# A change to a kernel

A Trainium2 kernel in raw Bass. Each change is traced through the code before it is run; then its result is given, and at the end why.

## The kernel

This version passes the check below.

~~~python
from contextlib import ExitStack
import numpy as np
import concourse.bass as bass
from concourse import mybir
F32 = mybir.dt.float32
F32R = mybir.dt.float32r
I32 = mybir.dt.int32
ALU = mybir.AluOpType
ACT = mybir.ActivationFunctionType
P = 128
FIELDS = 40
E = 32
PER = P // E
GROUPS = FIELDS // PER
NB = 256
TILES = NB // P
HALF = 2
QUADS = 4
UNITS = []
for _c in range(GROUPS):
    _n = PER * (_c + 1) - (1 if _c else 0)
    UNITS += [(_c, list(range(_s, min(_s + 4, _n)))) for _s in range(0, _n, 4)]
NU = len(UNITS)
UNIT_END = [sum(1 for c, _ in UNITS if c <= g) for g in range(GROUPS)]
BATCHES = (NU + 1) // 2
Z_SLOTS = E // PER
Z_BANKS = -(-BATCHES // Z_SLOTS)
ROW_SLOTS = 5
assert NU % 2 == 1 and GROUPS % 2 == 0 and GROUPS % ROW_SLOTS == 0 and Z_BANKS % 2 == 0
LEAD = 5
W_TILES = sum(PER * (c + 1) for c in range(GROUPS))
DENSE_AT = 16
def tile_of(c, i):
    return PER * c * (c + 1) // 2 + i
def steps_of(last):
    steps, pending = [], []
    def red(b):
        steps.extend(pending)
        pending.clear()
        steps.append(("red", b))
        if b % Z_SLOTS == Z_SLOTS - 1 or b == BATCHES - 1:
            pending.append(("layer1", b // Z_SLOTS))
    n = 0
    for c in range(GROUPS):
        count = UNIT_END[c] - n
        for at in range(count):
            if at == max(0, count - LEAD) and not (last and c == GROUPS - 1):
                steps.append(("turn", c + 1))
            steps.append(("gen", n))
            if n >= 3 and n % 2:
                red((n - 3) // 2)
            n += 1
    red(BATCHES - 2)
    red(BATCHES - 1)
    return steps + pending + [("layer2", 0), ("layer3", 0)]
def tower_kernel(nc, ids, tables, w_lay, w1_lay, b1, w2, b2, w3, dense_t, ident_in, select_in, out):
    batch = ids.shape[0]
    chunks = batch // NB
    H1, H2 = w2.shape
    M1, M2 = H1 // P, H2 // P
    KB = 2 * Z_BANKS
    PIECE = 10 * P
    pieces = W_TILES * P // PIECE
    GATHER = 16 * PER * TILES
    STACK = 16 * PER * QUADS
    MISC = 2 * GROUPS + M2 + 1
    ids_v = ids.rearrange("(k t p) f -> k p t f", t=TILES, p=P)
    out_v = out.rearrange("(k b) o -> k o b", b=NB)
    dense_v = dense_t.rearrange("d (k b) -> k d b", b=NB)
    with ExitStack() as ctx:
        def sb(name, shape, dt=F32):
            return ctx.enter_context(nc.sbuf_tensor(name, shape, dt))
        def ps(name, shape):
            return ctx.enter_context(nc.psum_tensor(name, shape, F32))
        def sem(name):
            return ctx.enter_context(nc.semaphore(name))
        w_stack = sb("w_stack", [P, W_TILES * P], F32R)
        v_stack = sb("v_stack", [P, FIELDS, NB], F32R)
        idx = sb("idx", [P, TILES, FIELDS], I32)
        rows = sb("rows", [P, ROW_SLOTS, TILES, P])
        e_t = sb("e_t", [P, 2, NB])
        parts = sb("parts", [P, 2, 2, NB], F32R)
        prod = sb("prod", [P, 3, 4 * NB])
        w1_sb = sb("w1_sb", [P, KB, H1])
        w2_sb = sb("w2_sb", [P, M1, H2])
        w3_sb = sb("w3_sb", [P, M2])
        b1_sb = sb("b1_sb", [P, M1])
        b2_sb = sb("b2_sb", [P, M2])
        ident = sb("ident", [P, P])
        select = sb("select", [P, Z_SLOTS, E])
        y_sb = sb("y_sb", [1, NB])
        late = sb("late", [P, 2 * PIECE])
        z_sb = late[:, 0:4 * NB].rearrange("p (s b) -> p s b", s=2)
        h1_sb = late[:, 4 * NB:(4 + M1) * NB].rearrange("p (m b) -> p m b", m=M1)
        h2_sb = late[:, (4 + M1) * NB:(4 + M1 + M2) * NB].rearrange("p (m b) -> p m b", m=M2)
        t_ps = ps("t_ps", [P, 2, 4 * NB])
        z_ps = ps("z_ps", [P, HALF * NB])
        h1_ps = ps("h1_ps", [P, M1, NB])
        misc_ps = ps("misc_ps", [P, 2 * NB])
        w_loaded = [sem(f"w_loaded{b}") for b in range(2)]
        w_rounded = sem("w_rounded")
        w_split = sem("w_split")
        consts = sem("consts")
        idx_loaded = [sem(f"idx_loaded{c}") for c in range(GROUPS)]
        gathered = [sem(f"gathered{c}") for c in range(GROUPS)]
        group_begun = sem("group_begun")
        turned = sem("turned")
        misc_read = sem("misc_read")
        split_done = sem("split_done")
        stacked = [sem(f"stacked{c}") for c in range(GROUPS)]
        gen_done = sem("gen_done")
        mult_done = sem("mult_done")
        red_done = sem("red_done")
        z_read = sem("z_read")
        dense_loaded = sem("dense_loaded")
        layer1_done = sem("layer1_done")
        h1_ready = sem("h1_ready")
        layer2_done = sem("layer2_done")
        layer3_done = sem("layer3_done")
        stored = sem("stored")
        CONSTS = 16 * 7
        block = ctx.enter_context(nc.Block())
        def per_chunk(eng, body):
            with eng.Fori(0, chunks - 1) as k:
                body(k, False)
            body(chunks - 1, True)
        @block.sync
        def _(sp):
            for c in range(GROUPS):
                fs = slice(PER * c, PER * c + PER)
                sp.dma_start(idx[:, :, fs], ids_v[0, :, :, fs]).then_inc(idx_loaded[c], 16)
            with sp.Fori(0, pieces // 2) as n:
                for b in range(2):
                    sp.wait_ge(w_split, 2 * n + b - 1 if b else 2 * n)
                    for q in range(QUADS):
                        sp.dma_start(late[E * q:E * q + E, b * PIECE:(b + 1) * PIECE],
                                     w_lay[:, bass.ds((2 * n + b) * PIECE, PIECE)]).then_inc(w_loaded[b], 16)
            def body(k, last):
                for c in range(GROUPS):
                    if c == 0:
                        sp.wait_ge(gen_done, k * NU)
                    sp.wait_ge(split_done, k * GROUPS + c + 1)
                    for a in range(PER):
                        for q in range(QUADS):
                            sp.dma_start(v_stack[E * q:E * q + E, PER * c + a, :].bitcast(F32),
                                         parts[E * a:E * a + E, c % 2, q % 2, :].bitcast(F32)).then_inc(stacked[c], 16)
                    if not last:
                        sp.wait_ge(gathered[c], (k + 1) * GATHER)
                        fs = slice(PER * c, PER * c + PER)
                        sp.dma_start(idx[:, :, fs], ids_v[k + 1, :, :, fs]).then_inc(idx_loaded[c], 16)
            per_chunk(sp, body)
        @block.gpsimd
        def _(pool):
            def body(k, first):
                for c in range(GROUPS):
                    pool.wait_ge(idx_loaded[c], (k + 1) * 16)
                    if not first or c >= ROW_SLOTS:
                        pool.wait_ge(turned, k * GROUPS + c + 1 - ROW_SLOTS)
                    pool.sem_inc(group_begun, 1)
                    for f in range(PER * c, PER * c + PER):
                        for t in range(TILES):
                            pool.indirect_dma_start(
                                out=rows[:, c % ROW_SLOTS, t, E * (f % PER):E * (f % PER) + E], out_offset=None,
                                in_=tables[f],
                                in_offset=bass.IndirectOffsetOnAxis(ap=idx[:, t, f:f + 1], axis=0),
                            ).then_inc(gathered[c], 16)
            body(0, True)
            with pool.Fori(1, chunks) as k:
                body(k, False)
        @block.scalar
        def _(act):
            act.dma_start(ident[:, :], ident_in).then_inc(consts, 16)
            act.dma_start(select[:, :, :], select_in).then_inc(consts, 16)
            act.dma_start(b1_sb[:, :], b1).then_inc(consts, 16)
            act.dma_start(b2_sb[:, :], b2).then_inc(consts, 16)
            act.dma_start(w3_sb[:, :], w3).then_inc(consts, 16)
            act.dma_start(w2_sb[:, :, :], w2.rearrange("(m p) n -> p m n", p=P)).then_inc(consts, 16)
            act.dma_start(w1_sb[:, :, :], w1_lay).then_inc(consts, 16)
            with act.Fori(0, pieces // 2) as n:
                for b in range(2):
                    act.wait_ge(w_loaded[b], (n + 1) * 16 * QUADS)
                    nc.scalar.copy(w_stack[:, bass.ds((2 * n + b) * PIECE, PIECE)],
                                   late[:, b * PIECE:(b + 1) * PIECE]).then_inc(w_rounded, 1)
            act.wait_ge(consts, CONSTS)
            def turn(k, c):
                at = c % GROUPS
                act.wait_ge(turned, k * GROUPS + c + 1)
                if c >= 2:
                    act.wait_ge(stacked[c - 2], (k + 1) * STACK)
                elif c == 1:
                    act.wait_ge(stacked[GROUPS - 1], k * STACK)
                if c >= 1:
                    act.wait_ge(mult_done, k * NU + (UNIT_END[c - 2] if c >= 2 else 0))
                nc.scalar.copy(parts[:, at % 2, 0, :], misc_ps[:, 0:NB]).then_inc(misc_read, 1)
                nc.scalar.copy(e_t[:, at % 2, :], misc_ps[:, 0:NB]).then_inc(misc_read, 1)
            def body(k, last):
                short = 2 if last else 0
                for kind, n in steps_of(last):
                    if kind == "turn":
                        turn(k, n)
                    elif kind == "red" and (n % Z_SLOTS == Z_SLOTS - 1 or n == BATCHES - 1):
                        zb = n // Z_SLOTS
                        act.wait_ge(red_done, k * NU + min(2 * n + 2, NU))
                        act.wait_ge(layer1_done, k * Z_BANKS + max(0, zb - 1))
                        if zb == 0:
                            act.wait_ge(w_split, pieces)
                        nc.scalar.copy(z_sb[:, zb % 2, :], z_ps[:, :]).then_inc(z_read, 1)
                        if zb == Z_BANKS - 1:
                            act.wait_ge(z_read, k * Z_BANKS + zb + 1)
                            act.dma_start(z_sb[DENSE_AT:DENSE_AT + dense_t.shape[0], zb % 2, NB:2 * NB],
                                          dense_v[k]).then_inc(dense_loaded, 16)
                    elif kind == "layer2":
                        act.wait_ge(layer1_done, (k + 1) * Z_BANKS)
                        for m in range(M1):
                            nc.scalar.activation(h1_sb[:, m, :], h1_ps[:, m, :], ACT.Relu,
                                                 bias=b1_sb[:, m:m + 1]).then_inc(h1_ready, 1)
                        act.wait_ge(layer2_done, k + 1)
                        for m in range(M2):
                            nc.scalar.activation(h2_sb[:, m, :], misc_ps[:, m * NB:(m + 1) * NB], ACT.Relu,
                                                 bias=b2_sb[:, m:m + 1]).then_inc(misc_read, 1)
                    elif kind == "layer3":
                        act.wait_ge(layer3_done, k + 1)
                        act.wait_ge(stored, k * 16)
                        nc.scalar.copy(y_sb[:, :], misc_ps[0:1, 0:NB]).then_inc(misc_read, 1)
                        act.wait_ge(misc_read, (k + 1) * MISC + 2 - short)
                        act.dma_start(out_v[k], y_sb[:, :]).then_inc(stored, 16)
            turn(0, 0)
            per_chunk(act, body)
            act.wait_ge(stored, chunks * 16)
        @block.vector
        def _(dve):
            with dve.Fori(0, pieces // 2) as n:
                for b in range(2):
                    dve.wait_ge(w_rounded, 2 * n + b + 1)
                    w_low = w_stack[P // 2:P, bass.ds((2 * n + b) * PIECE, PIECE)]
                    nc.vector.tensor_tensor(w_low, late[P // 2:P, b * PIECE:(b + 1) * PIECE],
                                            w_low.bitcast(F32), ALU.subtract).then_inc(w_split, 1)
            def lower_part(k, c):
                at = c % GROUPS
                dve.wait_ge(misc_read, k * MISC + 2 * c + 2)
                nc.vector.tensor_tensor(parts[:, at % 2, 1, :], e_t[:, at % 2, :],
                                        parts[:, at % 2, 0, :].bitcast(F32), ALU.subtract).then_inc(split_done, 1)
            def body(k, last):
                due = None
                for kind, n in steps_of(last):
                    if kind == "turn":
                        due = n
                    elif kind == "gen":
                        c, fields = UNITS[n]
                        cols = len(fields) * NB
                        dve.wait_ge(gen_done, k * NU + n + 1)
                        dve.wait_ge(red_done, k * NU + max(0, n - 2))
                        nc.vector.tensor_tensor(
                            prod[:, n % 3, 0:cols].rearrange("p (i b) -> p i b", b=NB),
                            t_ps[:, n % 2, 0:cols].rearrange("p (i b) -> p i b", b=NB),
                            e_t[:, c % 2, :].unsqueeze(1).broadcast_to([P, len(fields), NB]),
                            ALU.mult).then_inc(mult_done, 1)
                        if due is not None:
                            lower_part(k, due)
                            due = None
            lower_part(0, 0)
            per_chunk(dve, body)
        @block.tensor
        def _(pe):
            pe.wait_ge(consts, CONSTS)
            def turn(k, c):
                at = c % GROUPS
                pe.wait_ge(gathered[at], (k + (2 if c == GROUPS else 1)) * GATHER)
                if c >= 1:
                    pe.wait_ge(misc_read, k * MISC + 2 * c)
                for t in range(TILES):
                    mm = nc.tensor.transpose(misc_ps[:, t * P:(t + 1) * P], rows[:, at % ROW_SLOTS, t, :], ident[:, :])
                mm.then_inc(turned, 1)
            def body(k, last):
                short = 2 if last else 0
                for kind, n in steps_of(last):
                    if kind == "turn":
                        turn(k, n)
                    elif kind == "gen":
                        c, fields = UNITS[n]
                        if n == 0 or UNITS[n - 1][0] != c:
                            pe.wait_ge(stacked[c], (k + 1) * STACK)
                        pe.wait_ge(mult_done, k * NU + max(0, n - 1))
                        for a, i in enumerate(fields):
                            at = tile_of(c, i) * P
                            mm = nc.tensor.matmul(t_ps[:, n % 2, a * NB:(a + 1) * NB], w_stack[:, at:at + P],
                                                  v_stack[:, i, :], start=True, stop=True)
                        mm.then_inc(gen_done, 1)
                    elif kind == "red":
                        zb = n // Z_SLOTS
                        if n % Z_SLOTS == 0:
                            pe.wait_ge(z_read, k * Z_BANKS + zb)
                        units = range(2 * n, min(2 * n + 2, NU))
                        pe.wait_ge(mult_done, k * NU + units[-1] + 1)
                        for q in range(2 * len(units)):
                            u = units[q // 2]
                            cols = min(HALF * NB, len(UNITS[u][1]) * NB - (q % 2) * HALF * NB)
                            at = (q % 2) * HALF * NB
                            closes = n % Z_SLOTS == Z_SLOTS - 1 or n == BATCHES - (1 if q < 2 else 2)
                            mm = nc.tensor.matmul(z_ps[E * q:E * q + E, 0:cols], select[:, n % Z_SLOTS, :],
                                                  prod[:, u % 3, at:at + cols],
                                                  start=(n % Z_SLOTS == 0), stop=closes)
                            if q % 2:
                                mm.then_inc(red_done, 1)
                    elif kind == "layer1":
                        zb = n
                        pe.wait_ge(z_read, k * Z_BANKS + zb + 1)
                        for half in range(2):
                            kb = 2 * zb + half
                            if kb == KB - 1:
                                pe.wait_ge(dense_loaded, (k + 1) * 16)
                            for m in range(M1):
                                mm = nc.tensor.matmul(h1_ps[:, m, :], w1_sb[:, kb, m * P:(m + 1) * P],
                                                      z_sb[:, zb % 2, half * NB:(half + 1) * NB],
                                                      start=(kb == 0 and m % 2 == 0), stop=(kb == KB - 1),
                                                      skip_group_check=True)
                        mm.then_inc(layer1_done, 1)
                    elif kind == "layer2":
                        pe.wait_ge(misc_read, k * MISC + 2 * GROUPS + 2 - short)
                        pe.wait_ge(h1_ready, (k + 1) * M1)
                        for m in range(M2):
                            for j in range(M1):
                                mm = nc.tensor.matmul(misc_ps[:, m * NB:(m + 1) * NB],
                                                      w2_sb[:, j, m * P:(m + 1) * P], h1_sb[:, j, :],
                                                      start=(j == 0), stop=(j == M1 - 1))
                        mm.then_inc(layer2_done, 1)
                    elif kind == "layer3":
                        pe.wait_ge(misc_read, k * MISC + 2 * GROUPS + 2 - short + M2)
                        for j in range(M2):
                            mm = nc.tensor.matmul(misc_ps[0:1, 0:NB], w3_sb[:, j:j + 1], h2_sb[:, j, :],
                                                  start=(j == 0), stop=(j == M2 - 1))
                        mm.then_inc(layer3_done, 1)
            turn(0, 0)
            pe.wait_ge(w_split, pieces)
            per_chunk(pe, body)
def kernel(**inputs):
    import concourse.bacc as bacc
    from concourse.bass_utils import run_bass_kernel_spmd
    nc = bacc.Bacc("TRN2", target_bir_lowering=False, num_devices=1)
    arrays = {}
    def give(name, a):
        a = np.ascontiguousarray(a)
        arrays[name] = a
        return nc.dram_tensor(name, a.shape, mybir.dt.from_np(a.dtype), kind="ExternalInput").ap()
    def pair(i, j):
        return i * FIELDS - i * (i + 1) // 2 + j - i - 1
    def columns(name):
        return np.asarray(inputs[name]).reshape(-1, P).T
    w = np.asarray(inputs["L0_rec_W"])
    w_lay = np.zeros((E, W_TILES, PER, E), w.dtype)
    w_top1 = np.asarray(inputs["W_top1"])
    w1_lay = np.zeros((P, 2 * Z_BANKS, w_top1.shape[1]), w_top1.dtype)
    for n, (c, fields) in enumerate(UNITS):
        for a, i in enumerate(fields):
            batch, q = n // 2, 2 * (n % 2) + a // HALF
            for jj in range(PER):
                j = PER * c + jj
                if j > i:
                    w_lay[:, tile_of(c, i), jj, :] = w[pair(i, j)]
                    row = E * q + PER * (batch % Z_SLOTS) + jj
                    w1_lay[row, 2 * (batch // Z_SLOTS) + a % HALF] = w_top1[pair(i, j)]
    pairs = w.shape[0]
    w1_lay[DENSE_AT:DENSE_AT + w_top1.shape[0] - pairs, -1] = w_top1[pairs:]
    select = np.zeros((P, Z_SLOTS, E), np.float32)
    for s in range(Z_SLOTS):
        for p in range(P):
            select[p, s, PER * s + p // E] = 1.0
    ids = give("ids", inputs["ids"])
    tables = [give(f"tbl_{f}", inputs[f"tbl_{f}"]) for f in range(FIELDS)]
    args = [
        give("w_lay", w_lay.reshape(E, -1)), give("w1_lay", w1_lay), give("b1_lay", columns("b_top1")),
        give("W_top2", inputs["W_top2"]), give("b2_lay", columns("b_top2")), give("w3_lay", columns("W_top3")),
        give("dense_t", np.asarray(inputs["dense_ctx"]).T), give("ident_lay", np.eye(P, dtype=np.float32)),
        give("select_lay", select),
    ]
    batch = inputs["ids"].shape[0]
    out = nc.dram_tensor("y", (batch, 1), F32, kind="ExternalOutput").ap()
    tower_kernel(nc, ids, tables, *args, out)
    r = run_bass_kernel_spmd(nc, [arrays], core_ids=[0])
    return r.results[0]["y"]
~~~

## The check

Each version is built for the chip and then run in the instruction-level simulator with its race detector on. The run must end, and the outputs must be finite and agree with the reference within bounds. A version can fail by a data race, a semaphore race, a deadlock, NaN or inf, wrong values, a read of memory that it has not written, or a refusal by the build. The simulator fills memory that was never written with NaN and refuses most reads of bytes that still belong to an earlier tile.

## Change 1, to the kernel above

~~~diff
--- before.py
+++ after.py
@@ -26,33 +26,45 @@
 Z_SLOTS = E // PER
 Z_BANKS = -(-BATCHES // Z_SLOTS)
 ROW_SLOTS = 5
+UNIT_START = [0] + UNIT_END[:-1]
+LEAD = 8
+AHEAD = sum(1 for u in UNIT_START if u < LEAD)
+E_SLOTS = 5
+H2_TILES = 2
+TAIL = [("layer1", Z_BANKS - 1), ("layer2", 0), ("layer3", 0)]
+TAIL_AT = [2, 4, 6]
+assert AHEAD < E_SLOTS and GROUPS % E_SLOTS == 0
 assert NU % 2 == 1 and GROUPS % 2 == 0 and GROUPS % ROW_SLOTS == 0 and Z_BANKS % 2 == 0
-LEAD = 5
 W_TILES = sum(PER * (c + 1) for c in range(GROUPS))
 DENSE_AT = 16
 def tile_of(c, i):
     return PER * c * (c + 1) // 2 + i
-def steps_of(last):
+def steps_of(first, last):
+    turns = {}
+    for g in range(AHEAD, GROUPS + (0 if last else AHEAD)):
+        start = UNIT_START[g] if g < GROUPS else NU + UNIT_START[g - GROUPS]
+        turns.setdefault(start - LEAD, []).append(("turn", g))
+    tails = {} if first else dict(zip(TAIL_AT, TAIL))
     steps, pending = [], []
     def red(b):
         steps.extend(pending)
         pending.clear()
         steps.append(("red", b))
-        if b % Z_SLOTS == Z_SLOTS - 1 or b == BATCHES - 1:
+        if b % Z_SLOTS == Z_SLOTS - 1 and b != BATCHES - 1:
             pending.append(("layer1", b // Z_SLOTS))
-    n = 0
-    for c in range(GROUPS):
-        count = UNIT_END[c] - n
-        for at in range(count):
-            if at == max(0, count - LEAD) and not (last and c == GROUPS - 1):
-                steps.append(("turn", c + 1))
-            steps.append(("gen", n))
-            if n >= 3 and n % 2:
-                red((n - 3) // 2)
-            n += 1
+    for n in range(NU):
+        steps += turns.get(n, [])
+        steps.append(("gen", n))
+        if n >= 3 and n % 2:
+            red((n - 3) // 2)
+        if n in tails:
+            steps.append(tails[n])
     red(BATCHES - 2)
     red(BATCHES - 1)
-    return steps + pending + [("layer2", 0), ("layer3", 0)]
+    return steps
+def misc_reads(steps, until):
+    each = {"turn": 2, "layer2": H2_TILES, "layer3": 1}
+    return sum(each.get(kind, 0) for kind, _ in steps[:steps.index(until)])
 def tower_kernel(nc, ids, tables, w_lay, w1_lay, b1, w2, b2, w3, dense_t, ident_in, select_in, out):
     batch = ids.shape[0]
     chunks = batch // NB
@@ -62,8 +74,11 @@
     PIECE = 10 * P
     pieces = W_TILES * P // PIECE
     GATHER = 16 * PER * TILES
-    STACK = 16 * PER * QUADS
+    STACK = 16 * QUADS
     MISC = 2 * GROUPS + M2 + 1
+    assert M2 == H2_TILES
+    spread = nc.dram_tensor("spread", [GROUPS, P, 2, NB], F32, kind="Internal").ap()
+    spread_v = spread.rearrange("s (a e) h b -> s e a h b", e=E)
     ids_v = ids.rearrange("(k t p) f -> k p t f", t=TILES, p=P)
     out_v = out.rearrange("(k b) o -> k o b", b=NB)
     dense_v = dense_t.rearrange("d (k b) -> k d b", b=NB)
@@ -75,10 +90,10 @@
         def sem(name):
             return ctx.enter_context(nc.semaphore(name))
         w_stack = sb("w_stack", [P, W_TILES * P], F32R)
-        v_stack = sb("v_stack", [P, FIELDS, NB], F32R)
+        v_stack = sb("v_stack", [P, FIELDS - 1, NB], F32R)
         idx = sb("idx", [P, TILES, FIELDS], I32)
         rows = sb("rows", [P, ROW_SLOTS, TILES, P])
-        e_t = sb("e_t", [P, 2, NB])
+        e_t = sb("e_t", [P, E_SLOTS, NB])
         parts = sb("parts", [P, 2, 2, NB], F32R)
         prod = sb("prod", [P, 3, 4 * NB])
         w1_sb = sb("w1_sb", [P, KB, H1])
@@ -88,10 +103,10 @@
         b2_sb = sb("b2_sb", [P, M2])
         ident = sb("ident", [P, P])
         select = sb("select", [P, Z_SLOTS, E])
-        y_sb = sb("y_sb", [1, NB])
         late = sb("late", [P, 2 * PIECE])
         z_sb = late[:, 0:4 * NB].rearrange("p (s b) -> p s b", s=2)
         h1_sb = late[:, 4 * NB:(4 + M1) * NB].rearrange("p (m b) -> p m b", m=M1)
+        y_sb = h1_sb[0:1, 0, :]
         h2_sb = late[:, (4 + M1) * NB:(4 + M1 + M2) * NB].rearrange("p (m b) -> p m b", m=M2)
         t_ps = ps("t_ps", [P, 2, 4 * NB])
         z_ps = ps("z_ps", [P, HALF * NB])
@@ -107,6 +122,8 @@
         turned = sem("turned")
         misc_read = sem("misc_read")
         split_done = sem("split_done")
+        spread_out = [sem(f"spread_out{b}") for b in range(2)]
+        loads_begun = sem("loads_begun")
         stacked = [sem(f"stacked{c}") for c in range(GROUPS)]
         gen_done = sem("gen_done")
         mult_done = sem("mult_done")
@@ -121,33 +138,55 @@
         CONSTS = 16 * 7
         block = ctx.enter_context(nc.Block())
         def per_chunk(eng, body):
-            with eng.Fori(0, chunks - 1) as k:
-                body(k, False)
-            body(chunks - 1, True)
+            body(0, steps_of(True, False))
+            with eng.Fori(1, chunks - 1) as k:
+                body(k, steps_of(False, False))
+            body(chunks - 1, steps_of(False, True))
+        def misc_start(k):
+            return 2 * AHEAD if isinstance(k, int) and k == 0 else k * MISC + 2 * AHEAD - M2 - 1
+        def after(eng, semaphore, count):
+            if not (isinstance(count, int) and count <= 0):
+                eng.wait_ge(semaphore, count)
         @block.sync
         def _(sp):
             for c in range(GROUPS):
                 fs = slice(PER * c, PER * c + PER)
                 sp.dma_start(idx[:, :, fs], ids_v[0, :, :, fs]).then_inc(idx_loaded[c], 16)
-            with sp.Fori(0, pieces // 2) as n:
+            def load_pieces(n):
                 for b in range(2):
-                    sp.wait_ge(w_split, 2 * n + b - 1 if b else 2 * n)
+                    after(sp, w_split, 2 * n + b - 1)
                     for q in range(QUADS):
                         sp.dma_start(late[E * q:E * q + E, b * PIECE:(b + 1) * PIECE],
                                      w_lay[:, bass.ds((2 * n + b) * PIECE, PIECE)]).then_inc(w_loaded[b], 16)
-            def body(k, last):
-                for c in range(GROUPS):
-                    if c == 0:
-                        sp.wait_ge(gen_done, k * NU)
-                    sp.wait_ge(split_done, k * GROUPS + c + 1)
-                    for a in range(PER):
-                        for q in range(QUADS):
-                            sp.dma_start(v_stack[E * q:E * q + E, PER * c + a, :].bitcast(F32),
-                                         parts[E * a:E * a + E, c % 2, q % 2, :].bitcast(F32)).then_inc(stacked[c], 16)
-                    if not last:
-                        sp.wait_ge(gathered[c], (k + 1) * GATHER)
-                        fs = slice(PER * c, PER * c + PER)
-                        sp.dma_start(idx[:, :, fs], ids_v[k + 1, :, :, fs]).then_inc(idx_loaded[c], 16)
+            load_pieces(0)
+            with sp.Fori(1, pieces // 2) as n:
+                load_pieces(n)
+            def store(k, g):
+                sp.wait_ge(split_done, k * GROUPS + g + 1)
+                sp.dma_start(spread[g % GROUPS], parts[:, g % 2, :, :].bitcast(F32)).then_inc(spread_out[g % 2], 16)
+            def load(k, c, last):
+                sp.wait_ge(spread_out[c % 2], (k * (GROUPS // 2) + c // 2 + 1) * 16)
+                used = min(PER, FIELDS - 1 - PER * c)
+                for q in range(QUADS):
+                    sp.dma_start(v_stack[E * q:E * q + E, PER * c:PER * c + used, :].bitcast(F32),
+                                 spread_v[c, :, 0:used, q % 2, :]).then_inc(stacked[c], 16)
+                if not last:
+                    sp.wait_ge(gathered[c], (k + 1) * GATHER)
+                    fs = slice(PER * c, PER * c + PER)
+                    sp.dma_start(idx[:, :, fs], ids_v[k + 1, :, :, fs]).then_inc(idx_loaded[c], 16)
+            def body(k, steps):
+                last = ("turn", GROUPS) not in steps
+                after(sp, gen_done, k * NU)
+                sp.sem_inc(loads_begun, 1)
+                for c in range(AHEAD):
+                    load(k, c, last)
+                for kind, g in steps:
+                    if kind == "turn":
+                        store(k, g)
+                        if g < GROUPS:
+                            load(k, g, last)
+            for g in range(AHEAD):
+                store(0, g)
             per_chunk(sp, body)
         @block.gpsimd
         def _(pool):
@@ -182,50 +221,53 @@
                     nc.scalar.copy(w_stack[:, bass.ds((2 * n + b) * PIECE, PIECE)],
                                    late[:, b * PIECE:(b + 1) * PIECE]).then_inc(w_rounded, 1)
             act.wait_ge(consts, CONSTS)
-            def turn(k, c):
-                at = c % GROUPS
-                act.wait_ge(turned, k * GROUPS + c + 1)
-                if c >= 2:
-                    act.wait_ge(stacked[c - 2], (k + 1) * STACK)
-                elif c == 1:
-                    act.wait_ge(stacked[GROUPS - 1], k * STACK)
-                if c >= 1:
-                    act.wait_ge(mult_done, k * NU + (UNIT_END[c - 2] if c >= 2 else 0))
-                nc.scalar.copy(parts[:, at % 2, 0, :], misc_ps[:, 0:NB]).then_inc(misc_read, 1)
-                nc.scalar.copy(e_t[:, at % 2, :], misc_ps[:, 0:NB]).then_inc(misc_read, 1)
-            def body(k, last):
-                short = 2 if last else 0
-                for kind, n in steps_of(last):
+            def turn(k, g):
+                act.wait_ge(turned, k * GROUPS + g + 1)
+                after(act, spread_out[g % 2], (k * (GROUPS // 2) + g // 2) * 16)
+                before = g - E_SLOTS
+                after(act, mult_done, k * NU + (UNIT_END[before] if before >= 0 else 0))
+                nc.scalar.copy(parts[:, g % 2, 0, :], misc_ps[:, 0:NB]).then_inc(misc_read, 1)
+                nc.scalar.copy(e_t[:, g % E_SLOTS, :], misc_ps[:, 0:NB]).then_inc(misc_read, 1)
+            def tail(k, step, reads):
+                if step[0] == "layer1":
+                    act.wait_ge(layer1_done, (k + 1) * Z_BANKS)
+                    after(act, stored, k * 16)
+                    for m in range(M1):
+                        nc.scalar.activation(h1_sb[:, m, :], h1_ps[:, m, :], ACT.Relu,
+                                             bias=b1_sb[:, m:m + 1]).then_inc(h1_ready, 1)
+                elif step[0] == "layer2":
+                    act.wait_ge(layer2_done, k + 1)
+                    for m in range(M2):
+                        nc.scalar.activation(h2_sb[:, m, :], misc_ps[:, m * NB:(m + 1) * NB], ACT.Relu,
+                                             bias=b2_sb[:, m:m + 1]).then_inc(misc_read, 1)
+                else:
+                    act.wait_ge(layer3_done, k + 1)
+                    nc.scalar.copy(y_sb[:, :], misc_ps[0:1, 0:NB]).then_inc(misc_read, 1)
+                    act.wait_ge(misc_read, reads + 1)
+                    act.dma_start(out_v[k], y_sb[:, :]).then_inc(stored, 16)
+            def body(k, steps):
+                for step in steps:
+                    kind, n = step
                     if kind == "turn":
                         turn(k, n)
                     elif kind == "red" and (n % Z_SLOTS == Z_SLOTS - 1 or n == BATCHES - 1):
                         zb = n // Z_SLOTS
                         act.wait_ge(red_done, k * NU + min(2 * n + 2, NU))
-                        act.wait_ge(layer1_done, k * Z_BANKS + max(0, zb - 1))
-                        if zb == 0:
+                        after(act, layer1_done, k * Z_BANKS + max(0, zb - 1))
+                        if isinstance(k, int) and k == 0 and zb == 0:
                             act.wait_ge(w_split, pieces)
                         nc.scalar.copy(z_sb[:, zb % 2, :], z_ps[:, :]).then_inc(z_read, 1)
                         if zb == Z_BANKS - 1:
                             act.wait_ge(z_read, k * Z_BANKS + zb + 1)
                             act.dma_start(z_sb[DENSE_AT:DENSE_AT + dense_t.shape[0], zb % 2, NB:2 * NB],
                                           dense_v[k]).then_inc(dense_loaded, 16)
-                    elif kind == "layer2":
-                        act.wait_ge(layer1_done, (k + 1) * Z_BANKS)
-                        for m in range(M1):
-                            nc.scalar.activation(h1_sb[:, m, :], h1_ps[:, m, :], ACT.Relu,
-                                                 bias=b1_sb[:, m:m + 1]).then_inc(h1_ready, 1)
-                        act.wait_ge(layer2_done, k + 1)
-                        for m in range(M2):
-                            nc.scalar.activation(h2_sb[:, m, :], misc_ps[:, m * NB:(m + 1) * NB], ACT.Relu,
-                                                 bias=b2_sb[:, m:m + 1]).then_inc(misc_read, 1)
-                    elif kind == "layer3":
-                        act.wait_ge(layer3_done, k + 1)
-                        act.wait_ge(stored, k * 16)
-                        nc.scalar.copy(y_sb[:, :], misc_ps[0:1, 0:NB]).then_inc(misc_read, 1)
-                        act.wait_ge(misc_read, (k + 1) * MISC + 2 - short)
-                        act.dma_start(out_v[k], y_sb[:, :]).then_inc(stored, 16)
-            turn(0, 0)
+                    elif step in TAIL:
+                        tail(k - 1, step, misc_start(k) + misc_reads(steps, step))
+            for g in range(AHEAD):
+                turn(0, g)
             per_chunk(act, body)
+            for step in TAIL:
+                tail(chunks - 1, step, misc_start(chunks) - 2 * AHEAD + misc_reads(TAIL, step))
             act.wait_ge(stored, chunks * 16)
         @block.vector
         def _(dve):
@@ -235,52 +277,81 @@
                     w_low = w_stack[P // 2:P, bass.ds((2 * n + b) * PIECE, PIECE)]
                     nc.vector.tensor_tensor(w_low, late[P // 2:P, b * PIECE:(b + 1) * PIECE],
                                             w_low.bitcast(F32), ALU.subtract).then_inc(w_split, 1)
-            def lower_part(k, c):
-                at = c % GROUPS
-                dve.wait_ge(misc_read, k * MISC + 2 * c + 2)
-                nc.vector.tensor_tensor(parts[:, at % 2, 1, :], e_t[:, at % 2, :],
-                                        parts[:, at % 2, 0, :].bitcast(F32), ALU.subtract).then_inc(split_done, 1)
-            def body(k, last):
-                due = None
-                for kind, n in steps_of(last):
+            def lower_part(k, g, reads):
+                dve.wait_ge(misc_read, reads + 2)
+                nc.vector.tensor_tensor(parts[:, g % 2, 1, :], e_t[:, g % E_SLOTS, :],
+                                        parts[:, g % 2, 0, :].bitcast(F32), ALU.subtract).then_inc(split_done, 1)
+            def body(k, steps):
+                due = []
+                for step in steps:
+                    kind, n = step
                     if kind == "turn":
-                        due = n
+                        due.append(step)
                     elif kind == "gen":
                         c, fields = UNITS[n]
                         cols = len(fields) * NB
                         dve.wait_ge(gen_done, k * NU + n + 1)
-                        dve.wait_ge(red_done, k * NU + max(0, n - 2))
+                        after(dve, red_done, k * NU + max(0, n - 2))
                         nc.vector.tensor_tensor(
                             prod[:, n % 3, 0:cols].rearrange("p (i b) -> p i b", b=NB),
                             t_ps[:, n % 2, 0:cols].rearrange("p (i b) -> p i b", b=NB),
-                            e_t[:, c % 2, :].unsqueeze(1).broadcast_to([P, len(fields), NB]),
+                            e_t[:, c % E_SLOTS, :].unsqueeze(1).broadcast_to([P, len(fields), NB]),
                             ALU.mult).then_inc(mult_done, 1)
-                        if due is not None:
-                            lower_part(k, due)
-                            due = None
-            lower_part(0, 0)
+                        for turn in due:
+                            lower_part(k, turn[1], misc_start(k) + misc_reads(steps, turn))
+                        due.clear()
+            for g in range(AHEAD):
+                lower_part(0, g, 2 * g)
             per_chunk(dve, body)
         @block.tensor
         def _(pe):
             pe.wait_ge(consts, CONSTS)
-            def turn(k, c):
-                at = c % GROUPS
-                pe.wait_ge(gathered[at], (k + (2 if c == GROUPS else 1)) * GATHER)
-                if c >= 1:
-                    pe.wait_ge(misc_read, k * MISC + 2 * c)
+            def turn(k, g, reads):
+                pe.wait_ge(gathered[g % GROUPS], (k + 1 + g // GROUPS) * GATHER)
+                after(pe, misc_read, reads)
                 for t in range(TILES):
-                    mm = nc.tensor.transpose(misc_ps[:, t * P:(t + 1) * P], rows[:, at % ROW_SLOTS, t, :], ident[:, :])
+                    mm = nc.tensor.transpose(misc_ps[:, t * P:(t + 1) * P], rows[:, g % ROW_SLOTS, t, :], ident[:, :])
                 mm.then_inc(turned, 1)
-            def body(k, last):
-                short = 2 if last else 0
-                for kind, n in steps_of(last):
+            def layer1(k, zb):
+                pe.wait_ge(z_read, k * Z_BANKS + zb + 1)
+                for half in range(2):
+                    kb = 2 * zb + half
+                    if kb == KB - 1:
+                        pe.wait_ge(dense_loaded, (k + 1) * 16)
+                    for m in range(M1):
+                        mm = nc.tensor.matmul(h1_ps[:, m, :], w1_sb[:, kb, m * P:(m + 1) * P],
+                                              z_sb[:, zb % 2, half * NB:(half + 1) * NB],
+                                              start=(kb == 0 and m % 2 == 0), stop=(kb == KB - 1),
+                                              skip_group_check=True)
+                mm.then_inc(layer1_done, 1)
+            def tail(k, step, reads):
+                if step[0] == "layer1":
+                    layer1(k, step[1])
+                elif step[0] == "layer2":
+                    pe.wait_ge(misc_read, reads)
+                    pe.wait_ge(h1_ready, (k + 1) * M1)
+                    for m in range(M2):
+                        for j in range(M1):
+                            mm = nc.tensor.matmul(misc_ps[:, m * NB:(m + 1) * NB],
+                                                  w2_sb[:, j, m * P:(m + 1) * P], h1_sb[:, j, :],
+                                                  start=(j == 0), stop=(j == M1 - 1))
+                    mm.then_inc(layer2_done, 1)
+                else:
+                    pe.wait_ge(misc_read, reads)
+                    for j in range(M2):
+                        mm = nc.tensor.matmul(misc_ps[0:1, 0:NB], w3_sb[:, j:j + 1], h2_sb[:, j, :],
+                                              start=(j == 0), stop=(j == M2 - 1))
+                    mm.then_inc(layer3_done, 1)
+            def body(k, steps):
+                for step in steps:
+                    kind, n = step
                     if kind == "turn":
-                        turn(k, n)
+                        turn(k, n, misc_start(k) + misc_reads(steps, step))
                     elif kind == "gen":
                         c, fields = UNITS[n]
                         if n == 0 or UNITS[n - 1][0] != c:
                             pe.wait_ge(stacked[c], (k + 1) * STACK)
-                        pe.wait_ge(mult_done, k * NU + max(0, n - 1))
+                        after(pe, mult_done, k * NU + max(0, n - 1))
                         for a, i in enumerate(fields):
                             at = tile_of(c, i) * P
                             mm = nc.tensor.matmul(t_ps[:, n % 2, a * NB:(a + 1) * NB], w_stack[:, at:at + P],
@@ -289,7 +360,7 @@
                     elif kind == "red":
                         zb = n // Z_SLOTS
                         if n % Z_SLOTS == 0:
-                            pe.wait_ge(z_read, k * Z_BANKS + zb)
+                            after(pe, z_read, k * Z_BANKS + zb)
                         units = range(2 * n, min(2 * n + 2, NU))
                         pe.wait_ge(mult_done, k * NU + units[-1] + 1)
                         for q in range(2 * len(units)):
@@ -302,37 +373,16 @@
                                                   start=(n % Z_SLOTS == 0), stop=closes)
                             if q % 2:
                                 mm.then_inc(red_done, 1)
-                    elif kind == "layer1":
-                        zb = n
-                        pe.wait_ge(z_read, k * Z_BANKS + zb + 1)
-                        for half in range(2):
-                            kb = 2 * zb + half
-                            if kb == KB - 1:
-                                pe.wait_ge(dense_loaded, (k + 1) * 16)
-                            for m in range(M1):
-                                mm = nc.tensor.matmul(h1_ps[:, m, :], w1_sb[:, kb, m * P:(m + 1) * P],
-                                                      z_sb[:, zb % 2, half * NB:(half + 1) * NB],
-                                                      start=(kb == 0 and m % 2 == 0), stop=(kb == KB - 1),
-                                                      skip_group_check=True)
-                        mm.then_inc(layer1_done, 1)
-                    elif kind == "layer2":
-                        pe.wait_ge(misc_read, k * MISC + 2 * GROUPS + 2 - short)
-                        pe.wait_ge(h1_ready, (k + 1) * M1)
-                        for m in range(M2):
-                            for j in range(M1):
-                                mm = nc.tensor.matmul(misc_ps[:, m * NB:(m + 1) * NB],
-                                                      w2_sb[:, j, m * P:(m + 1) * P], h1_sb[:, j, :],
-                                                      start=(j == 0), stop=(j == M1 - 1))
-                        mm.then_inc(layer2_done, 1)
-                    elif kind == "layer3":
-                        pe.wait_ge(misc_read, k * MISC + 2 * GROUPS + 2 - short + M2)
-                        for j in range(M2):
-                            mm = nc.tensor.matmul(misc_ps[0:1, 0:NB], w3_sb[:, j:j + 1], h2_sb[:, j, :],
-                                                  start=(j == 0), stop=(j == M2 - 1))
-                        mm.then_inc(layer3_done, 1)
-            turn(0, 0)
+                    elif step in TAIL:
+                        tail(k - 1, step, misc_start(k) + misc_reads(steps, step))
+                    else:
+                        layer1(k, n)
+            for g in range(AHEAD):
+                turn(0, g, 2 * g)
             pe.wait_ge(w_split, pieces)
             per_chunk(pe, body)
+            for step in TAIL:
+                tail(chunks - 1, step, misc_start(chunks) - 2 * AHEAD + misc_reads(TAIL, step))
 def kernel(**inputs):
     import concourse.bacc as bacc
     from concourse.bass_utils import run_bass_kernel_spmd
~~~

### Trace

1. Hunks in order.
- Constants: `LEAD = 8`, `E_SLOTS = 5`, `TAIL`, `TAIL_AT`. `steps_of` is rebuilt and `misc_reads` is new.
- `STACK` becomes 64. A DRAM tensor `spread` is added.
- `v_stack` has 39 fields, `e_t` has 5 slots, and `y_sb` aliases `h1_sb[0:1, 0, :]`.
- Semaphores `spread_out[2]` and `loads_begun` are added.
- `per_chunk` peels chunk 0, and `misc_start` and `after` are added.
- sync: the first weight pieces are peeled, and `store`/`load` go through DRAM.
- scalar, vector, tensor: turns run up to four groups into the next chunk, and the tail of chunk k-1 runs inside chunk k.

2. Schedule. `UNIT_END` = 1,3,6,10,15,21,28,36,45,55, so NU=55, BATCHES=28 and Z_BANKS=4. Starts below 8 are 0,1,3,6, so AHEAD=4. Turns stand before gen 2 (g4), 7 (g5), 13, 20, 28, 37 (g9), 47 (g10), 48 (g11), 50 (g12) and 53 (g13). The last chunk stops at g9. No start-LEAD is negative. `("layer1", 3)` arises only from `TAIL`: batches 7, 15 and 23 give banks 0, 1 and 2, while 27%8=3 adds nothing. Each `steps.index` is therefore unique, and `pending` is empty at the end.

3. Do the `misc_read` counts agree? The prologue gives 8. Chunk 0 has ten turns, so 28, and `misc_start(1)` = 23+8-3 = 28. A middle chunk adds 20+3 = 23 = MISC. The last adds 12+3 = 15, reaching 23·chunks+5-8, which is the final tail's base. Inside chunk k: turn 4 takes +2, layer2 waits start+2, layer3 waits start+4, turn 5 waits start+5. Each PE write into `misc_ps` thus follows every earlier ACT read of that bank. Only ACT increments this semaphore, in its FIFO order.

4. Are `parts` and `spread_out` ordered? ACT turn g waits `(5k + g//2)*16` on its parity: g2 wants 16 (store 0), g4 wants 32 (store 2), g10 wants 16(5k+5), g4 of chunk k+1 wants 16(5k+7), the count after store 12. That is exactly all earlier stores of that parity, so two DMAs never share the semaphore in flight, which the Trainium skill's page "DMA: Bandwidth & Descriptors" warns about. DVE writes the low half after `reads + 2`, and sync stores after `split_done` 10k+g+1. Both halves are written by then.

5. Does a load read finished DRAM bytes? `load(k, c)` waits 16(5k+c//2+1). For c<4, k≥1 the source is store 10+c of chunk k-1, whose count is 5(k-1)+(10+c)//2+1, the same number. In chunk 0 the prologue stores supply it.
Can a store overwrite a slot still being loaded? Store 10 of chunk k hits `spread[0]`. It waits on lower_part 10, after gen 47, and PE had already waited `stacked[0]`. g13 and later g4 follow the same chain.

6. `v_stack`. The source slice is [32, used, 256], with e outermost, then a, then b. The destination `v_stack[E*q:E*q + E, PER*c:PER*c + used, :]` has the same shape, and its partition is dim 0. Group 9 has used=3, fields 36 to 38, and the highest i in `UNITS` is 38. Four DMAs give 64 = STACK. Overwriting starts after `gen_done` k·55. In mid-chunk, load(4) touches fields 16 to 19, which only gens from n=10 on read, after `stacked[4]`.

7. `e_t`. Group g uses slot g%5, and ten groups keep the mapping across chunks. Turn 4 waits mult_done 55k (old group 9). Turn 10 waits 55k+21 (group 5), and turn 13 waits 55k+45 (group 8). All are the right previous users. DVE's own split of that user precedes its multiplications. First reads by multiplication follow lower_part's `misc_read` wait on the same DVE queue.

8. Gathers. The turn for g10 waits `(k + 2)*GATHER`. Its idx comes from `load(k, 0, last)` at the chunk's start, after the old gathers finished. Pool for that group needs turned 10k+6, reached at g5. For g13 it needs 10k+9, reached at g8. There is no cycle, and slot g%5 matches c%5.

9. Tail. PE after gen 2 runs layer1(k-1,3), having `z_read` 4k and the dense load. ACT then writes h1, PE layer2 waits `h1_ready`, and ACT writes h2. PE's layer3 comes after gen 6. Could DVE hold this up? It blocks at lower_part 4 after gen 2, which needs ACT turn 4, and that needs store 12 of the former chunk, `turned` and mult_done 55k. All of these precede. Its next block is after gen 7, while PE layer3 needs only mult_done 55k+5 before it. The chain ends.
Bank 0 of the next z copy waits `layer1_done` 4k, which covers both slots. `h1_ps` is rewritten at red(8), after PE passed `h1_ready`.

10. Does `y_sb` inside `h1_sb` clash? The y copy follows `layer3_done`, hence after layer2's reads. The output DMA follows `misc_read` reads+1. The next h1 write waits `stored` for all former stores. h2 lies at columns 2048 to 2559 if M1=4 and M2=2, so it is not touched. The first use of `late` for z is behind `w_split` 22 in chunk 0, before any tail.

11. Weight pieces. The wait is now 2n-1 for b=0. Piece 2n reuses the buffer of piece 2n-2, whose split makes the count 2n-1, so it is exact. For b=1 the count 2n covers piece 2n-1. n=0 needs none.

12. Ends of waits. Dropped waits are those with an int count at or below 0. The ACT wait on `stacked[c-2]` went with the old direct DMA from `parts`, and `spread_out` takes over. `loads_begun` has no waiter. With chunks=1 the peeling would not work. The batch size is not printed; the chunk loops suggest several.

13. Space, with H1=512 and H2=256 inferred from four h1 tiles and `H2_TILES`: 112640+39936+320+5120+5120+4096+12288+16384+4096+32+512+1024+10240 = 211808 bytes, against about 212,800 (about 208 KiB). About 1,000 bytes remain, enough for rounding of small tensors. PSUM is unchanged at 8 banks. All new DMAs run on the SP queue between SBUF and DRAM, with no cast thanks to `bitcast(F32)`.

14. Forecast. No fault was found. The riskiest new access is the `spread` round trip, closed by `sp.wait_ge(spread_out[c % 2], ...)` for the read and by `stacked` through gens to `split_done` for the overwrite. Remaining doubt lies in the thin SBUF margin and the unprinted batch size. A pass is expected.

Verdict before the run: it passes the check (chance of passing: 85 in 100).

### Result

The version passed the check.

## Why change 1 passed

A near version failed with a semaphore race:

~~~text
SemaphoreRace: Activation (I-1078) waits for semaphore $129 spread_out >= 16, which can be met by SP (I-102) (incremented it to 16) and also by SP (I-104) (incremented it to 32): on hardware the wait may pass after either.
~~~

From that version to this one:

~~~diff
--- before.py
+++ after.py
@@ -123,5 +123,5 @@
         misc_read = sem("misc_read")
         split_done = sem("split_done")
-        spread_out = sem("spread_out")
+        spread_out = [sem(f"spread_out{b}") for b in range(2)]
         loads_begun = sem("loads_begun")
         stacked = [sem(f"stacked{c}") for c in range(GROUPS)]
@@ -164,7 +164,7 @@
             def store(k, g):
                 sp.wait_ge(split_done, k * GROUPS + g + 1)
-                sp.dma_start(spread[g % GROUPS], parts[:, g % 2, :, :].bitcast(F32)).then_inc(spread_out, 16)
+                sp.dma_start(spread[g % GROUPS], parts[:, g % 2, :, :].bitcast(F32)).then_inc(spread_out[g % 2], 16)
             def load(k, c, last):
-                sp.wait_ge(spread_out, (k * GROUPS + c + 1) * 16)
+                sp.wait_ge(spread_out[c % 2], (k * (GROUPS // 2) + c // 2 + 1) * 16)
                 used = min(PER, FIELDS - 1 - PER * c)
                 for q in range(QUADS):
@@ -224,5 +224,5 @@
             def turn(k, g):
                 act.wait_ge(turned, k * GROUPS + g + 1)
-                after(act, spread_out, (k * GROUPS + g - 1) * 16)
+                after(act, spread_out[g % 2], (k * (GROUPS // 2) + g // 2) * 16)
                 before = g - E_SLOTS
                 after(act, mult_done, k * NU + (UNIT_END[before] if before >= 0 else 0))
~~~

The place most easily broken is the reuse of `parts`: ACT may refill slot `g % 2` only when the DMA that stores its old content has finished. In the near version all stores raised one `spread_out`. The turn for g=2 waited for (2-1)*16 = 16. Stores 0 and 1 can be in flight together: store 1 waits only for `split_done`, and the ACT turn for g=1 has no count to wait for. The message names this: the wait for 16 can be met by SP I-102 or by SP I-104.

The skill page on DMA states the rule: engines finish independently, so two DMAs in flight on one semaphore can fill the count before the first has landed.

The passing version counts each parity apart. `after(act, spread_out[g % 2], (k * (GROUPS // 2) + g // 2) * 16)` asks for every earlier store from that slot: 16 for g=2, which only store 0 can supply. Store g follows `split_done`, which follows this ACT turn, so a semaphore never has two stores in flight. The load's wait, (5k + c//2 + 1)*16, likewise names one store. In the near version load 0 also waited for 16 on the shared semaphore; that this wait is racy too is likely, but the message does not name it.

The trace in hindsight. The forecast was right. Step 4 decided it: the parity counts 16, 32, 16(5k+5) and 16(5k+7) recount correctly, and it states that two stores never share a semaphore in flight, the very fault of the near version. Step 5's count for loads of the former chunk's stores also holds. Steps 10 and 13 rest on the inferred sizes M1=4 and H1=512, and step 12 on an unprinted batch size; M2=2, and with it H2=256, is enforced by `assert M2 == H2_TILES`. The pass settles that space and chunk count suffice for the tested input, not the inferred values themselves. The order on a chip was not run.

To carry over. When DMAs out of alternating buffers signal completion, check that each wait's count can be reached only by the stores it means: every other increment of that semaphore must be ordered after the wait or after the increments that the wait counts.
